# A change to a kernel

A Trainium2 kernel in raw Bass. Each change is traced through the code before it is run; then its result is given, and at the end why.

## The inputs

From the reference program:

~~~python
kernel_name = 'mk_gnn_ffn_d2_gnn_r8_d787f3'
~~~

The reference program's inputs, by name, type and shape:

~~~text
x: float32 [6250, 256]
src: int32 [106250]
dst: int32 [106250]
edge_weight: float32 [106250]
L0_ffn_Wr: float32 [256, 8]
L0_ffn_br: float32 [8]
L0_ffn_ln_g: float32 [8, 256]
L0_ffn_ln_b: float32 [8, 256]
L0_ffn_W1: float32 [8, 256, 1024]
L0_ffn_b1: float32 [8, 1024]
L0_ffn_W2: float32 [8, 1024, 256]
L0_ffn_b2: float32 [8, 256]
L1_gnn_W1: float32 [256, 256]
L1_gnn_b1: float32 [256]
L1_gnn_W2: float32 [256, 256]
L1_gnn_b2: float32 [256]
L1_gnn_gamma: float32 [256]
L1_gnn_beta: float32 [256]
L1_ffn_attention_mask: float32 [8, 1, 1, 512]
L1_ffn_wr: float32 [256, 1]
L1_ffn_br: float32 [1]
L1_ffn_w1: float32 [256, 1024]
L1_ffn_b1: float32 [1024]
L1_ffn_w2: float32 [1024, 256]
L1_ffn_b2: float32 [256]
~~~

## The kernel

This version passes the check below. Parts that the changes do not touch are left out, as marked.

~~~python
from contextlib import ExitStack
import concourse.bass as bass
from concourse import mybir
P = 128
ALU = mybir.AluOpType
ACT = mybir.ActivationFunctionType
F32 = mybir.dt.float32
BF16 = mybir.dt.bfloat16
I32 = mybir.dt.int32
I16 = mybir.dt.int16
AX = mybir.AxisListType
FAR = 1.0e6
EPS = 1.0e-5
IN_RANGE = "computed on the chip from counts, within its range for any input"
class Chain:
    def __init__(self, engine, sem):
        self.engine, self.sem, self.n, self.loop, self.k = engine, sem, 0, None, 0
    def __call__(self, instruction):
# ... lines 19 to 22 left out
        else:
            self.k += 1
            it, first, per = self.loop
            self.engine.wait_ge(self.sem, (it - first) * per + (self.n + self.k))
# ... lines 27 to 33 left out
def gnn_program(nc, x, src, dst, edge_weight, Wr, br, ln_g, ln_b, W1, b1, W2, b2,
                gW1, gb1, gW2, gb2, gamma, beta, fwr, fbr, fw1, fb1, fw2, fb2, out):
    N, D = x.shape
    E = src.shape[0]
    NE, H = W1.shape[0], W1.shape[2]
    T = -(-N // P)
    LAST = N - (T - 1) * P
    KC = D // P
    HC = H // P
    NBLK = -(-E // P)
    TAIL = E - (NBLK - 1) * P
    U = 16
# ... lines 46 to 49 left out
    NIT = -(-NIS // P)
    NIP = NIT * P
    W = D + 2
    EP = 125
    EC = E // EP
    assert EP * EC == E and EP < P
# ... lines 56 to 63 stand in the diff
    FPAD = T * P + P
    with ExitStack() as ctx:
# ... lines 66 to 71 left out
        raw = dram("edges_as_given", [NBLK, 3, P], I32)
        rec = dram("edge_blocks", [NBLK, 3, P], I32)
# ... lines 74 to 79 left out
        WORK = 4900
        SMALL = 2260
        reg_a = sb("reg_a", [P, NE * KC * H])
        reg_b = sb("reg_b", [P, NE * HC * D])
        tables = sb("tables", [P, 6 * NIP])
        work = sb("work", [P, WORK])
        small = sb("small", [P, SMALL])
        IOTA = sb("iota", [P, P])
        IDENT = sb("ident", [P, P])
        ONES = sb("ones", [P, P])
        TRI = sb("tri", [P, P])
        TRIB = sb("trib", [P, 2, P], BF16)
        PT = sb("param_t", [P, P])
        WRS = sb("wrs", [P, KC, NE])
        B2B = sb("b2_rows", [P, NE * D])
        BRB = sb("brb", [P, NE + 1])
        rows = sb("rows", [1, 3, NIP], I16)
# ... lines 97 to 109 stand in the diff
        RF = ta[:, NIP:NIP + NIT * 2 * P].rearrange("p (k a j) -> p k a j", k=NIT, a=2)
        CD = work[:, 0:NIP]
        DREL = tables[:, 0:NIP]
        WT = tables[:, NIP:2 * NIP]
        SRCI = tables[:, 2 * NIP:3 * NIP].bitcast(I32)
        SB = tables[:, 3 * NIP:4 * NIP]
        OUT_OF = tables[:, 4 * NIP:5 * NIP]
        CS = tables[:, 5 * NIP:6 * NIP]
        fw1s = tables[:, 0:KC * H].rearrange("p (c h) -> p c h", c=KC)
        fw2s = tables[:, KC * H:KC * H + HC * D].rearrange("p (c d) -> p c d", c=HC)
        ROW_D, ROW_SA, ROW_SB = range(3)
        def carve(start, *sizes):
            views, at = [], start
            for n in sizes:
                views.append(work[:, at:at + n])
                at += n
            assert at <= WORK
            return views
# ... lines 128 to 135 left out
        XR, XT, ZB = carve(0, 2 * CH * D, 2 * D, 2 * D)
        XR = XR.rearrange("p (s t d) -> p s t d", s=2, d=D)
        XT = XT.rearrange("p (s c n) -> p s c n", s=2, c=KC)
        ZB = ZB.rearrange("p (s d) -> p s d", s=2)
        TE = T * NE
        LG, PR, EQ, OHB, TOT, INC, TI = carve(0, TE, TE, TE, 2 * TE, 2 * TE, 2 * TE, 4 * T)
        A_OH = work[:, 0:4 * P]
        B_OH, C_OH = work[:, 3 * TE:3 * TE + 8 * NT], work[:, 3 * TE + 8 * NT:3 * TE + 12 * NT]
        assert 4 * P <= 2 * TE and 12 * NT <= 4 * TE
# ... lines 145 to 149 left out
        PR3, EQ3, LG3 = (a_.rearrange("p (t e) -> p t e", e=NE) for a_ in (PR, EQ, LG))
        OH1, OH2 = (OHB[:, k * TE:(k + 1) * TE].rearrange("p (t e) -> p t e", e=NE) for k in range(2))
# ... lines 152 to 163 stand in the diff
        GB1B, GB2B, GAMB, BETB, FB2B, FWRB = (tb[:, 2 * KC * D + k * D:2 * KC * D + (k + 1) * D] for k in range(6))
        FBR = BRB[:, NE:NE + 1]
        gate_t, gidx_t, sidx_t = (slot_t[:, k * (NT + 2):(k + 1) * (NT + 2)] for k in range(3))
        gidx_t, sidx_t = gidx_t.bitcast(I32), sidx_t.bitcast(I32)
# ... lines 168 to 171 left out
        BOH = sm(4 * 26).bitcast(BF16).rearrange("p (s n) -> p s n", s=4)
        STG, PIDX = sm(U).bitcast(I32), sm(U).bitcast(I32)
# ... lines 174 to 176 left out
        MV = sm(4 * T).rearrange("p (s t k) -> p s t k", s=2, k=2)
        MV6 = sm(2 * 6 * CH).rearrange("p (s t k) -> p s t k", s=2, k=6)
        SQ, RS, NB = (sm(2 * T).rearrange("p (s t) -> p s t", s=2) for _ in range(3))
        DO, DI, T1 = sm(T), sm(T), sm(T)
        EPSC, ZEROC, PCOL = sm(1), sm(1), sm(1)
# ... lines 182 to 188 left out
        VAL = sm(T)
        WV = sm(T)
        RM, PK = sm(T), sm(2 * T).rearrange("p (s t) -> p s t", s=2)
        DESC, TOFF, TLN, PB = (sm(NE) for _ in range(4))
        TLI = sm(NE).bitcast(I32)
# ... lines 194 to 199 left out
        ps = [ctx.enter_context(nc.psum_tensor(f"bank{k}", [P, 512], F32)) for k in range(8)]
        sems = {}
        def z(name):
            if name not in sems:
                sems[name] = ctx.enter_context(nc.semaphore(name))
            return sems[name]
# ... lines 206 to 209 left out
        def load_offsets(engine, row, i, most, n=4):
# ... lines 211 to 218 left out
        PE_, DVE_, SP_, ACT_ = (mybir.EngineType.PE, mybir.EngineType.DVE, mybir.EngineType.SP,
                                mybir.EngineType.Activation)
        block = ctx.enter_context(nc.Block())
        NORMS = dict(ln0=("a", 0), ln1=("a", 1), ln3=("a", 2), ln5=("a", 3), ln2=("b", 0), ln4=("b", 1))
        def norms(tag, what, c=0):
            which, before = NORMS[tag]
# ... lines 225 to 229 left out
        def rows_out(k, before, n=None):
# ... lines 231 to 234 left out
        CONST = 7
# ... lines 236 to 240 left out
        MOE = dict(tag="moe", tiles=NT, tiles_before=0, bias=4 * NE, gelu=ACT.Gelu, table=xn2_t, target=x2_t)
        FFN = dict(tag="ffn", tiles=NFT, tiles_before=NT, bias=4 * NE + NE * HC, gelu=ACT.Gelu_apprx_tanh, table=xn4_t, target=out)
        TILES_BEFORE = dict(rt=0, c1=T, c2=2 * T)
        BEFORE = dict(p1=NI, p2=2 * NI)
        def expert(engine, j):
            return nc.values_load_multi_w_load_instructions(
                etab[0:1, bass.ds(j, 1)], engines=[engine], min_val=0, max_val=NE - 1,
                skip_runtime_bounds_check_because=IN_RANGE)[1][0]
        def per_node(a_, n=NE):
            return a_.rearrange("p (t o) -> p t o", o=1).to_broadcast([P, a_.shape[1], n])
        def per_column(a_, n):
            return a_.rearrange("p (o d) -> p o d", o=1).to_broadcast([P, n, a_.shape[1]])
# ... lines 253 to 267 left out
        def _(sp):
# ... lines 269 to 277 left out
            sp.dma_start(X[0:LAST, T - 1, :], x[(T - 1) * P:N, :]).then_inc(z(f"x_in{NCH - 1}"), 16)
# ... lines 279 to 288 left out
            for a in (ln_g.rearrange("e (c p) -> (e c) p", p=P), ln_b.rearrange("e (c p) -> (e c) p", p=P),
                      b1.rearrange("e (c p) -> (e c) p", p=P), fb1.rearrange("(c p) -> c p", p=P)):
                sp.dma_start(PT[r:r + a.shape[0], :], a).then_inc(z("par_in"), 16)
                r += a.shape[0]
            sp.dma_start(WRS[:, :, :], Wr.rearrange("(c p) e -> p c e", p=P)).then_inc(z("par_in"), 16)
            sp.dma_start(B2B[:], row1(b2.rearrange("e d -> (e d)"), NE * D)).then_inc(z("par_in"), 16)
            sp.dma_start(BRB[:, 0:NE], row1(br, NE)).then_inc(z("par_in"), 16)
            sp.dma_start(FBR, row1(fbr, 1)).then_inc(z("par_in"), 16)
            message_loads(sp, SP_, 0)
# ... lines 298 to 302 left out
                    sp.wait_ge(*norms("ln2", "norm", c - 2))
                    sp.dma_start(nodes(xn2_t, c - 3), XR[:, (c - 3) % 2, :, :]).then_inc(z(f"rows_out{(c - 3) % 2}"), 16)
# ... lines 305 to 316 stand in the diff
                sp.dma_start(X[:, c * CH:(c + 1) * CH, :], nodes(x2_t, c)).then_inc(z(f"x_in{c}"), 16)
            for l, a in enumerate((gW1, gW2)):
# ... lines 319 to 330 left out
            sp.dma_start(fw1s[:, :, :], fw1.rearrange("(c p) h -> p c h", p=P)).then_inc(z("fw_in"), 16)
            sp.dma_start(fw2s[:, :, :], fw2.rearrange("(c p) d -> p c d", p=P)).then_inc(z("fw_in"), 16)
# ... lines 333 to 338 left out
            sp.dma_start(out[(T - 1) * P:N, :], X[0:LAST, T - 1, :]).then_inc(z("sum_out"), 16)
# ... lines 340 to 342 left out
            for k in range(2):
                sp.wait_ge(z(f"net_added{k}"), 16 * ((NT + NFT) // 2))
        @block.gpsimd
        def _(pool):
            g = nc.gpsimd
            ok = dict(allow_small_or_imprecise_dtypes=True)
            g.iota(IOTA[:], [[1, P]], base=0, channel_multiplier=0, **ok).then_inc(z("const"), 1)
            g.iota(J7, [[P, NIT]], base=0, channel_multiplier=1, **ok).then_inc(z("const"), 1)
            g.iota(PCOL, [[0, 1]], base=0, channel_multiplier=1, **ok).then_inc(z("const"), 1)
            g.memset(ONES[:], 1.0).then_inc(z("const"), 1)
            g.memset(IDENT[:], 0.0).then_inc(z("const"), 1)
            pool.wait_ge(z("const"), 5)
            g.affine_select(out=IDENT[:], in_=IDENT[:], compare_op=ALU.not_equal, fill=1.0, base=0,
                            pattern=[[1, P]], channel_multiplier=-1).then_inc(z("const"), 1)
            g.affine_select(out=TRI[:], in_=ONES[:], compare_op=ALU.is_gt, fill=0.0, base=0,
                            pattern=[[1, P]], channel_multiplier=-1).then_inc(z("const"), 1)
            pool.wait_ge(z("rec_in"), 9 * 16)
            pool.wait_ge(z("disorder_set"), 1)
            with pool.If(disorder(POOL_) > 0):
# ... lines 362 to 364 left out
                with pool.Fori(0, NBLK) as b_:
                    pool.dma_start(EDGE[:, :], raw[bass.ds(b_, 1), :, :].rearrange("b a j -> j (b a)"),
                                   allow_slow_non_contiguous=True).then_inc(z("fix_in"), 16)
                    pool.wait_ge(z("fix_idx"), b_ + 1)
                    pool.sem_inc(z("turn"), 1)
                    for a_ in range(3):
                        pool.wait_ge(z("const"), CONST)
# ... lines 372 to 376 left out
                    pool.wait_ge(z("fix_in"), b_ * 64 + 80)
# ... lines 378 to 384 left out
            with pool.Fori(0, NI, U) as i0:
                for u in range(U):
                    pool.wait_ge(z("m_row"), i0 + u + 1)
                    pool.wait_ge(z("m_idx"), i0 + u + 1)
                    pool.sem_inc(z("turn"), 1)
                    pool.wait_ge(z("const"), CONST)
                    g.indirect_dma_start(msgs, bass.IndirectOffsetOnAxis(ap=PIDX[:, u:u + 1], axis=0),
                                         G[:, u, :], None, bounds_check=E - 1, oob_is_err=False
                                         ).then_inc(z(f"ring_dma{u}"), 16)
# ... lines 394 to 429 stand in the diff
                        if u % 8 == 0:
                            pool.wait_ge(z(f"{tag}_stg"), i0 + u + 8)
                        if not first:
                            pool.wait_ge(z(f"{tag}_mm"), i0 + u + 1 - U)
                        if u % 8 == 0 or not first:
                            pool.sem_inc(z("turn"), 1)
                        pool.wait_ge(z("const"), CONST)
                        g.indirect_dma_start(G[:, u, 0:D], None, table,
                                             bass.IndirectOffsetOnAxis(ap=STG[:, u:u + 1], axis=0)
# ... lines 439 to 442 left out
            def chunk(c):
                w_ = slice(c * CH, (c + 1) * CH)
                return X[:, w_, :], ACC[:, w_, 0:D]
# ... lines 446 to 450 left out
            for k in range(2):
                pool.wait_ge(*rows_out(k, 0))
# ... lines 453 to 459 stand in the diff
            gathers("p1", conv1_t)
            pool.wait_ge(z("tail_in"), 8 * 16)
            pool.wait_ge(*norms("ln3", "norm", NCH))
            g.tensor_tensor(X, X, per_column(BETB, T), ALU.add).then_inc(z("beta_in"), 1)
# ... lines 464 to 467 left out
            for c in range(NCH):
                x_, h = chunk(c)
                pool.wait_ge(*norms("ln5", "norm", c + 1))
                g.tensor_tensor(h, h, per_column(GAMB, CH), ALU.mult).then_inc(z("scaled"), 1)
# ... lines 472 to 481 left out
        def _(act):
            a = nc.scalar
            astep = Chain(act, z("a_step"))
            def ln_std(tag, c, s=0):
                act.wait_ge(*norms(tag, "var", c + 1))
                a.activation(SQ[:, s, c * CH:(c + 1) * CH], MV[:, s, c * CH:(c + 1) * CH, 1], ACT.Sqrt,
                             bias=EPSC).then_inc(norms(tag, "std")[0], 1)
            def ln_apply(tag, c, src, dst_, s=0, between=None):
                act.wait_ge(*norms(tag, "scale", c + 1))
                for i in range(CH):
                    t = c * CH + i
                    ins = a.activation(dst_(i), src(i), ACT.Identity, bias=NB[:, s, t:t + 1], scale=RS[:, s, t:t + 1])
                    if between is not None:
                        between(t)
                ins.then_inc(norms(tag, "norm")[0], 1)
# ... lines 497 to 521 left out
            with act.Fori(U, NI, U) as i0:
                message_body(i0, False)
            message_loads(act, ACT_, 1)
# ... lines 525 to 527 left out
            def scale_onehots(tag, tiles, steps, value):
                for n in range(steps):
                    s, t = n // T, n % T
                    act.wait_ge(z(f"{tag}_oh"), n + 1)
                    a.activation(B_OH[:, n % 4, 0:tiles], C_OH[:, n % 4, 0:tiles], ACT.Copy, scale=IDT[:, t:t + 1])
# ... lines 533 to 555 stand in the diff
                        if not first:
                            for u in range(h, h + 8):
                                act.wait_ge(z(f"ring_dma{u}"), i0 + BEFORE[tag])
                        a.copy(STG[:, h:h + 8], SRCI[:, bass.ds(i0 + h, 8)]).then_inc(z(f"{tag}_stg"), 8)
                body(0, True)
                with act.Fori(U, NI, U) as i0:
# ... lines 562 to 624 left out
        def _(v):
            step = Chain(v, z("v_step"))
            def ln_stats(tag, c, src_, s=0):
                if c:
                    v.wait_ge(*norms(tag, "var", c))
                for i in range(CH):
                    ins = v.bn_stats(MV6[:, s, i, :], src_(i))
                step(ins)
                for i in range(CH):
                    ins = v.bn_aggr(MV[:, s, c * CH + i, :], MV6[:, s, i, :])
                ins.then_inc(norms(tag, "var")[0], 1)
# ... lines 636 to 640 left out
            def ln_scale(tag, c, s=0, extra=None):
                w_ = slice(c * CH, (c + 1) * CH)
# ... lines 643 to 649 left out
                v.scalar_tensor_tensor(n, MV[:, s, w_, 0], -1.0, r, ALU.mult, ALU.mult).then_inc(norms(tag, "scale")[0], 1)
# ... lines 651 to 657 left out
            v.engine_nop().then_inc(z("pads_set"), 1)
# ... lines 659 to 663 left out
            v.wait_ge(z("const"), 7)
            v.tensor_copy(TRIB[:, 0, :], TRI[:])
            v.tensor_scalar(TRIB[:, 1, :], TRI[:], -1.0, 1.0, ALU.mult, ALU.add)
            v.tensor_scalar(SGN, IOTA[:, 1:T], -0.5, None, ALU.add).then_inc(z("small_set"), 1)
# ... lines 668 to 684 left out
            v.engine_nop().then_inc(z("counted_d"), 1)
# ... lines 686 to 688 left out
            v.engine_nop().then_inc(z("counted_s"), 1)
# ... lines 690 to 745 left out
            v.engine_nop().then_inc(z("blocks_set"), 1)
            step(v.tensor_copy(DISORDER, ps[0][:, T + 1:T + 2]))
            v.engine_nop().then_inc(z("disorder_set"), 1)
            with v.If(disorder(DVE_) > 0):
                fix = Chain(v, z("fix_step"))
                with v.Fori(0, NBLK) as b_:
                    fix.enter(b_, 0, 9)
                    v.wait_ge(z("fix_in"), b_ * 64 + 32)
                    v.wait_ge(z("fix_rank"), b_ * 2 + 1)
# ... lines 755 to 758 left out
                    v.wait_ge(z("fix_rank"), b_ * 2 + 2)
# ... lines 760 to 770 left out
            row_out(lambda o_, i_: v.tensor_scalar(o_, i_, float(D), None, ALU.mult).then_inc(z("row_used"), 1),
                    rows[0:1, ROW_D, :])
            to_rows(ATC)
            row_out(lambda o_, i_: v.tensor_copy(o_, i_).then_inc(z("row_used"), 1), CD)
            v.wait_ge(z("totals_s"), 1)
            attributes(ps[0][:, 52:52 + T + 1], source=True)
            v.engine_nop().then_inc(z("starts_set"), 1)
            to_rows(ATB)
            row_out(lambda o_, i_: v.tensor_scalar(o_, i_, float(D + 1), None, ALU.mult).then_inc(z("row_used"), 1),
                    rows[0:1, ROW_SA, :])
            to_rows(ATK)
            row_out(lambda o_, i_: v.tensor_copy(o_, i_).then_inc(z("row_used"), 1), rows[0:1, ROW_SB, :])
            to_rows(ATC)
            row_out(lambda o_, i_: v.tensor_copy(o_, i_).then_inc(z("row_used"), 1), CS)
            v.wait_ge(z("row_used"), 10)
            v.engine_nop().then_inc(z("rows_set"), 5)
# ... lines 787 to 817 left out
            def message_body(i0, first):
                for u in range(U):
                    i = i0 + u
                    onehots(i + 1, u + 1, not (first and u < 3))
                    if u % 8 == 0:
                        if not first:
                            for w_ in range(u, u + 8):
                                v.wait_ge(z(f"ring_dma{w_}"), i0)
                        v.tensor_copy(G[:, u:u + 8, D + 1], SRCI[:, bass.ds(i, 8)]).then_inc(z("m_src"), 8)
# ... lines 827 to 840 left out
            def s_onehots(i):
                w_ = i % U
# ... lines 843 to 845 left out
                v.tensor_tensor(rel, G[:, w_:w_ + 4, D + 1], CS[:, i:i + 4], ALU.subtract).then_inc(z("s_rel"), 4)
# ... lines 847 to 863 left out
            def inv_root(tag, r, y):
                v.engine_nop().then_inc(z(f"{tag}_y"), 1)
# ... lines 866 to 868 left out
            def invert(tag, tiles, steps):
# ... lines 870 to 878 left out
                step(v.tensor_scalar(r, ps[2][:, 0:tiles], 1.0, 0.0, ALU.subtract, ALU.max))
                step(v.tensor_copy(gidx_t[:, 0:tiles], r))
                step(v.tensor_scalar(free, ps[2][:, 0:tiles], 0.0, SC[:, 0:1], ALU.is_equal, ALU.mult))
                step(v.scalar_tensor_tensor(r, ps[2][:, 0:tiles], -1.0, free, ALU.add, ALU.add))
                step(v.tensor_copy(sidx_t[:, 0:tiles], r))
                step(v.tensor_copy(gate_t[:, 0:tiles], ps[2][:, tiles:2 * tiles]))
                v.engine_nop().then_inc(z("slots"), 1)
            def places(pos, n):
                step(v.tensor_copy(TII[:, 0, 0:n, :], pos[:, 0:n, :]))
                step(v.tensor_scalar(TII[:, 1, 0:n, :], TII[:, 0, 0:n, :], P - 1, None, ALU.bitwise_and))
# ... lines 889 to 957 stand in the diff
                                    ).then_inc(z(f"{tag}_oh"), 1)
                def body(i0):
                    for u in range(U):
                        i = i0 + u
                        if u % 4 == 0:
                            offs = load_offsets(DVE_, ROW_D, i, (T - 1) * (D + 1))
# ... lines 964 to 966 left out
                        acc = ACCf[:, bass.ds(offs[u % 4], D + 1)]
# ... lines 968 to 971 left out
                v.engine_nop().then_inc(z(f"{tag}_add"), 1)
# ... lines 973 to 999 left out
            v.engine_nop().then_inc(z("logits_set"), 1)
# ... lines 1001 to 1025 left out
            step(v.tensor_copy(EXC.rearrange(et, e=NE), ps[1][:, 0:TE].rearrange("p (t e) -> p e t", e=NE)))
            step(v.memset(EQ, 1.0))
            step(v.tensor_tensor_scan(INC[:, 0:TE], EQ, EXC, 0.0, ALU.mult, ALU.add))
# ... lines 1029 to 1041 stand in the diff
            for k, oh in enumerate((OH1, OH2)):
                step(v.tensor_tensor(oh, oh, PA, ALU.mult))
                step(v.tensor_reduce(PK[:, k, :], oh, AX.X, ALU.add))
            step(v.tensor_scalar(RM, VAL, -FAR, FAR, ALU.mult, ALU.add))
            for k in range(2):
                step(v.tensor_tensor(PK[:, k, :], PK[:, k, :], RM, ALU.add))
# ... lines 1048 to 1058 stand in the diff
                if c < NCH:
                    v.wait_ge(z(f"x_in{c}"), 16 * (2 + (c == NCH - 1)))
# ... lines 1061 to 1067 left out
            v.engine_nop().then_inc(z("conv_ready"), 1)
# ... lines 1069 to 1084 left out
            v.engine_nop().then_inc(z("conv_ready"), 1)
# ... lines 1086 to 1112 left out
            def counted(ins, n=1):
                ins.then_inc(z("cnt_set"), 1)
# ... lines 1115 to 1119 left out
            THR, SIGN, KTH, NEED = (SC[:, k:k + 1] for k in range(2, 6))
            CAND, KEEP = SC[:, 6:13], SC[:, 13:20]
# ... lines 1122 to 1127 left out
            for low, bits in SEARCH:
                n = (1 << bits) - 1
                for k in range(n):
                    ins = v.tensor_scalar(CAND[:, k:k + 1].bitcast(I32), THR.bitcast(I32), (k + 1) << low, None,
                                          ALU.bitwise_or)
                step(ins)
                for k in range(n):
                    ins = v.scalar_tensor_tensor(EQ[:, T * k:T * k + T], RM, CAND[:, k:k + 1], VAL, ALU.is_ge,
# ... lines 1136 to 1145 left out
            def prefix(n):
                v.engine_nop().then_inc(z("mark_set"), 1)
# ... lines 1148 to 1172 left out
        def _(pe):
# ... lines 1174 to 1192 left out
            pe.wait_ge(z("const"), CONST)
            totals("d", 0, "d")
            pe.wait_ge(z("disorder_set"), 1)
            with pe.If(disorder(PE_) > 0):
                pe.matmul(ps[5][:, 0:T], ONES[0:1, :], ST[0:1, 0:T], start=True, stop=False, skip_group_check=True
                          ).then_inc(z("fix_rank"), 1)
                with pe.Fori(0, NBLK) as b_:
                    pe.wait_ge(z("fix_tile"), b_ + 1)
                    pe.matmul(ps[5][:, 0:T], TRIB[:, 0, :], BOH[:, 0, 0:T], start=False, stop=False,
                              skip_group_check=True).then_inc(z("fix_rank"), 1)
                    pe.wait_ge(z("fix_idx"), b_ + 1)
# ... lines 1204 to 1211 left out
            for k in range(NIT):
# ... lines 1213 to 1215 left out
                for a_ in range(3):
                    src_ = RF[:, k, a_, :] if a_ < 2 else recs[:, k, 2, :].bitcast(F32)
                    ins = pe.transpose(ps[3 + k % 2][:, a_ * P:(a_ + 1) * P], src_, IDENT[:])
                ins.then_inc(z("rec_t"), 1)
            def transpose_oh(i, j, wait_free):
# ... lines 1221 to 1223 left out
                pe.transpose(ps[j % 2][:, 0:P], OH[:, j % 4, :], IDENT[:]).then_inc(z("m_tr"), 1)
# ... lines 1225 to 1229 left out
            def rank(i, j, which, note):
                ins = pe.matmul(ps[2][:, 0:T], TRIB[:, which, :], BOH[:, j % 4, 0:T], start=False, stop=False,
                                skip_group_check=True)
                if note:
                    ins.then_inc(z("m_rank"), 1)
# ... lines 1235 to 1266 left out
            def tile_products(tag, t, width, rhs, bank, at, between=None):
                def transposes(t_):
                    if t_ >= 2:
                        pe.wait_ge(z("tile_xt"), t_ - 1 + TILES_BEFORE[tag])
                    for c in range(KC):
                        ins = pe.transpose(ps[t_ % 2][:, c * P:(c + 1) * P], ACC[:, t_, c * P:(c + 1) * P], IDENT[:])
                    ins.then_inc(z("tile_tr"), 1)
                if t == 0:
                    transposes(0)
                if t + 1 < T:
                    if between is not None:
# ... lines 1278 to 1280 left out
                for c in range(KC):
                    ins = pe.matmul(ps[bank][:, at:at + width], XT[:, t % 2, c, :], rhs(c), start=(c == 0),
# ... lines 1283 to 1356 stand in the diff
                for n in range(steps):
                    pe.wait_ge(z(f"{tag}_scaled"), n + 1)
                    pe.matmul(ps[2][:, 0:2 * tiles], A_OH[:, n % 4, :], B_OH[:, n % 4, 0:2 * tiles], start=False,
                              stop=(n == steps - 1), skip_group_check=True).then_inc(z(f"{tag}_inv"), 1)
            def item_products(tag):
                def body(i0, first):
# ... lines 1363 to 1375 left out
            pe.transpose(ps[3][:, 0:P], PT[:], IDENT[:]).then_inc(z("par_t"), 1)
            pe.wait_ge(*norms("ln1", "norm", 1))
            for t in range(T):
                def normed(t_):
                    pe.wait_ge(*norms("ln1", "norm", t_ // CH + 1))
                tile_products("rt", t, NE, lambda c: WRS[:, c, :], 2, t * NE, normed)
            pe.wait_ge(z("choice_set"), 1)
# ... lines 1383 to 1389 stand in the diff
            item_products("p1")
            pe.wait_ge(z("tail_in"), 8 * 16)
# ... lines 1392 to 1403 left out
            for n, (_, bits) in enumerate([(0, 1)] + SEARCH + [(0, 1)]):
                pe.wait_ge(z("cnt_set"), n + 1)
                w_ = (1 << bits) - 1
                pe.matmul(ps[1][:, 0:w_], ONES[:], CNTS[:, 0:w_], start=True, stop=True).then_inc(z("cnt_sum"), 1)
# ... lines 1408 to 1434 left out
~~~

## The check

Each version is built for the chip and then run in the instruction-level simulator with its race detector on. The run must end, and the outputs must be finite and agree with the reference within bounds. A version can fail by a data race, a semaphore race, a deadlock, NaN or inf, wrong values, a read of memory that it has not written, or a refusal by the build. The simulator fills memory that was never written with NaN and refuses most reads of bytes that still belong to an earlier tile. The race detector takes semaphore waits and drains, with what follows from them, as order. Queue order serves between TensorE's matmuls and transposes, except in the row-tile case below; on another engine it does not order a compute instruction's write after an earlier compute instruction's read, whatever the distance. It also counts as data races, when nothing orders them, two engines on one PSUM bank and 32-partition quadrant, reads included; two matmuls from different row tiles of one tiling mode into one bank and quadrant; and two Pool instructions in which different Q7 cores both read or both write the same 16 partitions, the cores being counted from each operand's start partition. A wait on an engine's compute instruction covers its earlier compute instructions. Most reads of SBUF or PSUM bytes last written under another tensor's name are refused, padding included.

## Change 1, to the kernel above

~~~diff
--- before.py
+++ after.py
@@ -56,8 +56,8 @@
     CH = 7
     NCH = T // CH
     assert CH * NCH == T
-    NT = (2 * N - NE) // P + NE
-    NT += NT % 2
+    PP = 2 * P
+    NT = 2 * ((2 * N - NE) // PP + NE)
     KSEL = max(1, N // 2) - 1
     NF = -(-KSEL // P)
     FLAST = KSEL - (NF - 1) * P
@@ -97,13 +97,13 @@
         etab = sb("etab", [1, NT + 4], I32)
         slot_t = sb("slot_t", [P, 3 * (NT + 2)])
         X = reg_a[:, 0:T * D].rearrange("p (t d) -> p t d", d=D)
-        w1s = reg_a[:, :].rearrange("p (e c h) -> p e c h", e=NE, c=KC)
+        W1B = [reg_a[:, k * KC * H:(k + 1) * KC * H].rearrange("p (c h) -> p c h", c=KC) for k in range(2)]
         XNf = reg_b[:, 0:T * D]
         XN = XNf.rearrange("p (t d) -> p t d", d=D)
         ACCf = reg_b[:, 0:T * (D + 1)]
         ACC = ACCf.rearrange("p (t d) -> p t d", d=D + 1)
         w2s = reg_b[:, :].rearrange("p (e c d) -> p e c d", e=NE, c=HC)
-        w1f, w2ff = reg_a[:, :], reg_b[:, :]
+        w2ff = reg_b[:, :]
         recs = reg_b[:, T * D:T * D + NIT * 3 * P].bitcast(I32).rearrange("p (k a j) -> p k a j", k=NIT, a=3)
         ta = reg_a[:, T * D:]
         DG = ta[:, 0:NIP].rearrange("p (k n) -> p k n", n=P)
@@ -152,12 +152,11 @@
         EXC, PA = TOT[:, 0:TE], TOT[:, TE:2 * TE].rearrange("p (t e) -> p t e", e=NE)
         HILO = TI[:, 0:4 * T].rearrange("p (h s t) -> p h s t", h=2, s=2)
         TII = EQ[:, 0:4 * T].bitcast(I32).rearrange("p (h s t) -> p h s t", h=2, s=2)
-        HS, HTS, GX, XE, YT, YO, NIDX = carve(0, H, H, 2 * D, 2 * D, D, 2 * D, 4)
-        HTS = HTS.rearrange("p (c n) -> p c n", c=HC)
-        GX = GX.rearrange("p (s d) -> p s d", s=2)
-        XE = XE.rearrange("p (s c n) -> p s c n", s=2, c=KC)
-        YO = YO.rearrange("p (s d) -> p s d", s=2)
-        GIDX, SIDX = NIDX[:, 0:2].bitcast(I32), NIDX[:, 2:4].bitcast(I32)
+        HTB, GX, XE, YO, HS = carve(0, HC * PP, 2 * D, KC * PP, 2 * D, D)
+        HT = [h_.rearrange("p (c n) -> p c n", c=HC) for h_ in (HTB, tables[:, 4 * NIP:4 * NIP + HC * PP])]
+        GX = GX.rearrange("p (h d) -> p h d", h=2)
+        XE = XE.rearrange("p (c n) -> p c n", c=KC)
+        YO = YO.rearrange("p (h d) -> p h d", h=2)
         tb = reg_b[:, T * (D + 1):]
         SOH = tb[:, 0:8 * P].rearrange("p (s n) -> p s n", s=8)
         gws = tb[:, 0:2 * KC * D].rearrange("p (l c d) -> p l c d", l=2, c=KC)
@@ -305,12 +304,17 @@
             sp.dma_start(x2_t[T * P:FPAD, :], X[:, 0, :]).then_inc(z("x1_out"), 16)
             sp.wait_ge(z("x1_out"), 16 * (NCH + 1))
             sp.wait_ge(*norms("ln1", "norm", NCH))
-            for e in range(NE):
-                sp.dma_start(w1s[:, e, :, :], W1[e].rearrange("(c p) h -> p c h", p=P)).then_inc(z("w1_in"), 16)
             sp.wait_ge(z("tile_mm"), T)
             sp.wait_ge(*norms("ln2", "norm", NCH))
             for e in range(NE):
                 sp.dma_start(w2s[:, e, :, :], W2[e].rearrange("(c p) d -> p c d", p=P)).then_inc(z("w2_in"), 16)
+            sp.wait_ge(z("experts_set"), 1)
+            for j in range(NT // 2):
+                e = expert(SP_, j)
+                if j >= 2:
+                    sp.wait_ge(z("net_mm1"), (j - 1) * HC)
+                sp.dma_start(W1B[j % 2], W1[bass.ds(e, 1), :, :].rearrange("o (c p) h -> p (o c) h", p=P)
+                             ).then_inc(z(f"w1_in{j % 2}"), 16)
             for k in range(2):
                 sp.wait_ge(z(f"net_added{k}"), 16 * (NT // 2))
             for c in range(NCH):
@@ -394,36 +398,29 @@
             pool.wait_ge(z("m_mm"), NI)
             g.memset(ACCf[:, ACC_CUT:], 0.0).then_inc(z("acc_zero"), 1)
             def network(tag, tiles, tiles_before, table, target, **_):
-                def gather(j, s, dynamic=True):
-                    pool.wait_ge(z("net_gidx"), j + 1 + tiles_before)
-                    if dynamic:
-                        pool.wait_ge(z("net_tr"), j - 1 + tiles_before)
-                        pool.sem_inc(z("turn"), 1)
-                    pool.wait_ge(z("const"), CONST)
-                    g.indirect_dma_start(GX[:, s, :], None, table,
-                                         bass.IndirectOffsetOnAxis(ap=GIDX[:, s:s + 1], axis=0)
-                                         ).then_inc(z(f"net_in{s}"), 16)
-                def scatter(j, s, last):
-                    pool.wait_ge(z("net_out"), j + 1 + tiles_before)
-                    if last is not None:
-                        pool.wait_ge(z(f"net_added{1 - s}"), last + tiles_before * 8)
-                    pool.sem_inc(z("turn"), 1)
-                    pool.wait_ge(z("const"), CONST)
-                    g.indirect_dma_start(target, bass.IndirectOffsetOnAxis(ap=SIDX[:, s:s + 1], axis=0),
-                                         YO[:, s, :], None, compute_op=ALU.add).then_inc(z(f"net_added{s}"), 16)
-                gather(0, 0, False)
-                gather(1, 1, False)
-                gather(2, 0)
-                gather(3, 1)
-                scatter(0, 0, None)
-                with pool.Fori(1, tiles - 4, 2) as j0:
-                    gather(j0 + 3, 0)
-                    scatter(j0, 1, j0 * 8 + 8)
-                    gather(j0 + 4, 1)
-                    scatter(j0 + 1, 0, j0 * 8 + 8)
-                scatter(tiles - 3, 1, (tiles - 2) * 8)
-                scatter(tiles - 2, 0, (tiles - 2) * 8)
-                scatter(tiles - 1, 1, tiles * 8)
+                pairs, before = tiles // 2, tiles_before // 2
+                def gather(j):
+                    if j:
+                        pool.wait_ge(z("net_tr"), j + before)
+                    for h in range(2):
+                        g.indirect_dma_start(GX[:, h, :], None, table,
+                                             bass.IndirectOffsetOnAxis(ap=gidx_t[:, 2 * j + h:2 * j + h + 1], axis=0)
+                                             ).then_inc(z(f"net_in{h}"), 16)
+                def scatter(j):
+                    for h in range(2):
+                        pool.wait_ge(z("net_out"), 2 * (j + before) + h + 1)
+                        if j or h:
+                            pool.wait_ge(z(f"net_added{1 - h}"), 16 * (j + before + h))
+                        g.indirect_dma_start(target, bass.IndirectOffsetOnAxis(
+                            ap=sidx_t[:, 2 * j + h:2 * j + h + 1], axis=0),
+                            YO[:, h, :], None, compute_op=ALU.add).then_inc(z(f"net_added{h}"), 16)
+                pool.wait_ge(z("slots"), 1 + (tag == "ffn"))
+                for j in range(min(3, pairs)):
+                    gather(j)
+                for j in range(pairs):
+                    if j + 3 < pairs:
+                        gather(j + 3)
+                    scatter(j)
             def gathers(tag, table):
                 def body(i0, first):
                     for u in range(U):
@@ -453,7 +450,7 @@
             network(**MOE)
             for k in range(2):
                 pool.wait_ge(z(f"net_added{k}"), 16 * (NT // 2))
-            pool.wait_ge(z("net_mm2"), NT)
+            pool.wait_ge(z("net_mm2"), NT // 2)
             g.memset(ACCf, 0.0).then_inc(z("acc1_zero"), 1)
             for k in range(2):
                 pool.wait_ge(*rows_out(k, 1))
@@ -533,23 +530,17 @@
                     a.activation(B_OH[:, n % 4, tiles:2 * tiles], C_OH[:, n % 4, 0:tiles], ACT.Copy, scale=value(s, t)
                                  ).then_inc(z(f"{tag}_scaled"), 1)
             def network(tag, tiles, tiles_before, bias, gelu, **_):
-                def hidden(j, e, first):
-                    act.wait_ge(z("net_htr"), j + 1 + tiles_before)
-                    if not first:
-                        act.wait_ge(z("net_mm2"), j + tiles_before)
+                pairs, before = tiles // 2, tiles_before // 2
+                act.wait_ge(z("slots"), 1 + (tag == "ffn"))
+                for j in range(pairs):
+                    e = expert(ACT_, j) if tag == "moe" else None
+                    if j >= 2:
+                        act.wait_ge(z("net_mm2"), j - 1 + before)
                     for k in range(HC):
                         col = bias + k if e is None else e * HC + (bias + k)
-                        ins = a.activation(HTS[:, k, :], ps[3 + k // 4][:, k % 4 * P:(k % 4 + 1) * P], gelu,
-                                           bias=PT[:, bass.ds(col, 1)])
-                    ins.then_inc(z("net_gelu"), 1)
-                def e_(j):
-                    return expert(ACT_, j) if tag == "moe" else None
-                act.wait_ge(z("slots"), 1 + (tag == "ffn"))
-                hidden(0, e_(0), True)
-                hidden(1, e_(1), False)
-                with act.Fori(2, tiles, 2) as j0:
-                    for s in range(2):
-                        hidden(j0 + s, e_(j0 + s), False)
+                        act.wait_ge(z("net_mm1"), (j + before) * HC + k // 2 * 2 + 2)
+                        a.activation(HT[j % 2][:, k, :], ps[1 + k // 2][:, k % 2 * PP:(k % 2 + 1) * PP], gelu,
+                                     bias=PT[:, bass.ds(col, 1)]).then_inc(z("net_gelu"), 1)
             def staging(tag):
                 def body(i0, first):
                     for h in range(0, U, 8):
@@ -889,69 +880,39 @@
                 step(v.tensor_scalar(TII[:, 0, 0:n, :], TII[:, 0, 0:n, :], 7, None, ALU.arith_shift_right))
                 step(v.tensor_copy(HILO[:, :, 0:n, :], TII[:, :, 0:n, :]))
             def network(tag, tiles, tiles_before, **_):
+                pairs, before = tiles // 2, tiles_before // 2
                 experts = tag == "moe"
-                def e_(j):
-                    return expert(DVE_, j) if experts else None
-                def stage_in(j, s, h0, first):
-                    if not first:
-                        v.wait_ge(z(f"net_in{s}"), h0 + tiles_before * 8)
-                    v.tensor_copy(GIDX[:, s:s + 1], gidx_t[:, bass.ds(j, 1)]).then_inc(z("net_gidx"), 1)
-                def normed(j, s, e):
-                    v.wait_ge(z("net_tr"), j + 1 + tiles_before)
-                    for c in range(KC):
-                        i_ = ps[0][:, c * P:(c + 1) * P]
-                        if experts:
-                            ins = v.tensor_scalar(XE[:, s, c, :], i_, PT[:, bass.ds(e * KC + c, 1)],
+                def normed(j, e):
+                    v.wait_ge(z("net_tr"), j + 1 + before)
+                    if j:
+                        v.wait_ge(z("net_mm1"), (j + before) * HC)
+                    if experts:
+                        for c in range(KC):
+                            ins = v.tensor_scalar(XE[:, c, :], ps[0][:, c * PP:(c + 1) * PP],
+                                                  PT[:, bass.ds(e * KC + c, 1)],
                                                   PT[:, bass.ds(e * KC + (NE * KC + c), 1)], ALU.mult, ALU.add)
-                        else:
-                            ins = v.tensor_copy(XE[:, s, c, :], i_)
+                    else:
+                        ins = v.tensor_copy(XE.rearrange("p c n -> p (c n)"), ps[0][:, 0:KC * PP])
                     ins.then_inc(z("net_xe"), 1)
-                def hidden(j, first):
-                    v.wait_ge(z("net_mm1"), j + 1 + tiles_before)
-                    if not first:
-                        v.wait_ge(z("net_htr"), j + tiles_before)
-                    v.tensor_copy(HS[:, 0:512], ps[1][:, 0:512])
-                    v.tensor_copy(HS[:, 512:H], ps[2][:, 0:H - 512]).then_inc(z("net_hs"), 1)
-                def result(j, s, e, h0, first):
-                    v.wait_ge(z("net_mm2"), j + 1 + tiles_before)
-                    if not first:
-                        v.wait_ge(z(f"net_added{s}"), h0 + tiles_before * 8)
-                    v.tensor_copy(SIDX[:, s:s + 1], sidx_t[:, bass.ds(j, 1)])
+                def result(j, e):
+                    v.wait_ge(z("net_mm2"), j + 1 + before)
+                    if j:
+                        for h in range(2):
+                            v.wait_ge(z(f"net_added{h}"), 16 * (j + before))
                     b_ = B2B[:, bass.ds(e * D, D)] if experts else FB2B
-                    v.tensor_tensor(YO[:, s, :], ps[5 + s][:, 0:D], b_, ALU.add).then_inc(z("net_y"), 1)
-                    v.wait_ge(z("net_y"), j + 1 + tiles_before)
-                    v.tensor_scalar(YO[:, s, :], YO[:, s, :], gate_t[:, bass.ds(j, 1)], None, ALU.mult
-                                    ).then_inc(z("net_out"), 1)
-                stage_in(0, 0, 0, True)
-                stage_in(1, 1, 0, True)
-                normed(0, 0, e_(0))
-                hidden(0, True)
-                normed(1, 1, e_(1))
-                stage_in(2, 0, 16, False)
-                hidden(1, False)
-                normed(2, 0, e_(2))
-                stage_in(3, 1, 16, False)
-                result(0, 0, e_(0), 0, True)
-                def pair(j0, first):
-                    h0 = j0 * 8
-                    hidden(j0, False)
-                    normed(j0 + 1, 1, e_(j0 + 1))
-                    stage_in(j0 + 2, 0, h0 + 16, False)
-                    result(j0 - 1, 1, e_(j0 - 1), None if first else h0 - 16, first)
-                    hidden(j0 + 1, False)
-                    normed(j0 + 2, 0, e_(j0 + 2))
-                    stage_in(j0 + 3, 1, h0 + 16, False)
-                    result(j0, 0, e_(j0), h0, False)
-                pair(2, True)
-                with v.Fori(4, tiles - 2, 2) as j0:
-                    pair(j0, False)
-                j0, h0 = tiles - 2, (tiles - 2) * 8
-                hidden(j0, False)
-                normed(j0 + 1, 1, e_(j0 + 1))
-                result(j0 - 1, 1, e_(j0 - 1), h0 - 16, False)
-                hidden(j0 + 1, False)
-                result(j0, 0, e_(j0), h0, False)
-                result(j0 + 1, 1, e_(j0 + 1), h0, False)
+                    v.tensor_tensor(YO, ps[5 + j % 2][:, :].rearrange("p (h d) -> p h d", h=2), per_column(b_, 2),
+                                    ALU.add).then_inc(z("net_y"), 1)
+                    v.wait_ge(z("net_y"), j + 1 + before)
+                    for h in range(2):
+                        v.tensor_scalar(YO[:, h, :], YO[:, h, :], gate_t[:, 2 * j + h:2 * j + h + 1], None, ALU.mult
+                                        ).then_inc(z("net_out"), 1)
+                es = {}
+                for j in range(pairs + 2):
+                    if j < pairs:
+                        es[j] = expert(DVE_, j) if experts else None
+                        normed(j, es[j])
+                    if j >= 2:
+                        result(j - 2, es.pop(j - 2))
             def item_sums(tag):
                 def onehot(i, j):
                     v.tensor_scalar(OH[:, j % 4, :], IOTA[:], DREL[:, bass.ds(i, 1)], None, ALU.is_equal
@@ -1029,13 +990,13 @@
             step(v.tensor_tensor(EXC, INC[:, 0:TE], EXC, ALU.subtract))
             end, start = INC[:, 0:TE].rearrange(et, e=NE)[:, :, T - 1], EXC.rearrange(et, e=NE)[:, :, 0]
             step(v.tensor_tensor(TLN, end, start, ALU.subtract))
-            step(v.tensor_scalar(TLN, TLN, float(P - 1), None, ALU.add))
+            step(v.tensor_scalar(TLN, TLN, float(PP - 1), None, ALU.add))
             step(v.tensor_copy(TLI, TLN))
-            step(v.tensor_scalar(TLI, TLI, 7, None, ALU.arith_shift_right))
+            step(v.tensor_scalar(TLI, TLI, 8, None, ALU.arith_shift_right))
             step(v.tensor_copy(TLN, TLI))
             step(v.tensor_tensor_scan(TOFF, ONES[:, 0:NE], TLN, 0.0, ALU.mult, ALU.add))
             step(v.tensor_tensor(TOFF, TOFF, TLN, ALU.subtract))
-            step(v.scalar_tensor_tensor(PB, TOFF, float(P), start, ALU.mult, ALU.subtract))
+            step(v.scalar_tensor_tensor(PB, TOFF, float(PP), start, ALU.mult, ALU.subtract))
             r3 = ps[0][:, 0:TE].rearrange("p (t e) -> p t e", e=NE)
             step(v.tensor_tensor(PA, r3, EXC.rearrange("p (e t) -> p t e", e=NE), ALU.add))
             step(v.tensor_tensor(PA, PA, per_column(PB, T), ALU.add))
@@ -1048,11 +1009,12 @@
             step(v.tensor_scalar(IDT, IOTA[:, 0:T], float(P), PCOL, ALU.mult, ALU.add))
             step(v.tensor_scalar(IDT, IDT, 1.0, None, ALU.add))
             places(PK, 2)
-            ef = work[:, 0:NT]
-            step(v.tensor_scalar(ef, IOTA[:, 0:NT], TOFF[:, 1:2], None, ALU.is_ge))
+            ef = work[:, 0:NT // 2]
+            step(v.tensor_scalar(ef, IOTA[:, 0:NT // 2], TOFF[:, 1:2], None, ALU.is_ge))
             for e in range(2, NE):
-                step(v.scalar_tensor_tensor(ef, IOTA[:, 0:NT], TOFF[:, e:e + 1], ef, ALU.is_ge, ALU.add))
-            step(v.tensor_copy(etab[0:1, 0:NT], ef[0:1, :]))
+                step(v.scalar_tensor_tensor(ef, IOTA[:, 0:NT // 2], TOFF[:, e:e + 1], ef, ALU.is_ge, ALU.add))
+            step(v.tensor_copy(etab[0:1, 0:NT // 2], ef[0:1, :]))
+            v.engine_nop().then_inc(z("experts_set"), 1)
             invert("moe", NT, 2 * T)
             network(**MOE)
             for c in range(NCH + 1):
@@ -1283,74 +1245,51 @@
                                     stop=(c == KC - 1))
                 ins.then_inc(z("tile_mm"), 1)
             def network(tag, tiles, tiles_before, **_):
+                pairs, before = tiles // 2, tiles_before // 2
                 experts = tag == "moe"
-                def e_(j):
-                    return expert(PE_, j) if experts else None
-                def transposes(j, s, h0, first):
-                    pe.wait_ge(z(f"net_in{s}"), h0 + tiles_before * 8)
-                    if not first:
-                        pe.wait_ge(z("net_xe"), j + tiles_before)
-                    for c in range(KC):
-                        ins = pe.transpose(ps[0][:, c * P:(c + 1) * P], GX[:, s, c * P:(c + 1) * P], IDENT[:])
+                def transposes(j):
+                    for h in range(2):
+                        pe.wait_ge(z(f"net_in{h}"), 16 * (j + 1 + before))
+                    if j:
+                        pe.wait_ge(z("net_xe"), j + before)
+                    for h in range(2):
+                        for c in range(KC):
+                            ins = pe.transpose(ps[0][:, c * PP + h * P:c * PP + (h + 1) * P],
+                                               GX[:, h, c * P:(c + 1) * P], IDENT[:])
                     ins.then_inc(z("net_tr"), 1)
-                def product1(j, s, e, first):
-                    pe.wait_ge(z("net_xe"), j + 1 + tiles_before)
-                    if not first:
-                        pe.wait_ge(z("net_hs"), j + tiles_before)
-                    for h in range(0, H, 512):
+                def product1(j):
+                    pe.wait_ge(z("net_xe"), j + 1 + before)
+                    if experts:
+                        pe.wait_ge(z(f"w1_in{j % 2}"), 16 * (j // 2 + 1))
+                    for k in range(HC):
+                        if j and k % 2 == 0:
+                            pe.wait_ge(z("net_gelu"), (j - 1 + before) * HC + k + 2)
                         for c in range(KC):
-                            w_ = (w1f[:, bass.ds(e * (KC * H) + (c * H + h), 512)] if experts
-                                  else fw1s[:, c, h:h + 512])
-                            ins = pe.matmul(ps[1 + h // 512][:, :], XE[:, s, c, :], w_, start=(c == 0),
-                                            stop=(c == KC - 1))
-                    ins.then_inc(z("net_mm1"), 1)
-                def product2(j, s, e, first):
-                    pe.wait_ge(z("net_gelu"), j + 1 + tiles_before)
-                    if not first:
-                        pe.wait_ge(z("net_y"), j - 1 + tiles_before)
-                    for k in range(HC):
-                        w_ = w2ff[:, bass.ds(e * (HC * D) + k * D, D)] if experts else fw2s[:, k, :]
-                        ins = pe.matmul(ps[5 + s][:, 0:D], HTS[:, k, :], w_, start=(k == 0), stop=(k == HC - 1))
+                            w_ = (W1B[j % 2] if experts else fw1s)[:, c, k * P:(k + 1) * P]
+                            ins = pe.matmul(ps[1 + k // 2][:, k % 2 * PP:(k % 2 + 1) * PP], w_, XE[:, c, :],
+                                            start=(c == 0), stop=(c == KC - 1))
+                        ins.then_inc(z("net_mm1"), 1)
+                def product2(j, e):
+                    pe.wait_ge(z("net_gelu"), (j + 1 + before) * HC)
+                    if j >= 2:
+                        pe.wait_ge(z("net_y"), j - 1 + before)
+                    for h in range(2):
+                        for k in range(HC):
+                            w_ = w2ff[:, bass.ds(e * (HC * D) + k * D, D)] if experts else fw2s[:, k, :]
+                            ins = pe.matmul(ps[5 + j % 2][:, h * D:(h + 1) * D], HT[j % 2][:, k, h * P:(h + 1) * P], w_,
+                                            start=(k == 0), stop=(k == HC - 1))
                     ins.then_inc(z("net_mm2"), 1)
-                def hidden_t(j, first):
-                    pe.wait_ge(z("net_hs"), j + 1 + tiles_before)
-                    if not first:
-                        pe.wait_ge(z("net_gelu"), j + tiles_before)
-                    for k in range(HC):
-                        ins = pe.transpose(ps[3 + k // 4][:, k % 4 * P:(k % 4 + 1) * P], HS[:, k * P:(k + 1) * P],
-                                           IDENT[:])
-                    ins.then_inc(z("net_htr"), 1)
                 pe.wait_ge(z("slots"), 1 + (not experts))
-                transposes(0, 0, 16, True)
-                product1(0, 0, e_(0), True)
-                transposes(1, 1, 16, False)
-                hidden_t(0, True)
-                product1(1, 1, e_(1), False)
-                transposes(2, 0, 32, False)
-                product2(0, 0, e_(0), True)
-                hidden_t(1, False)
-                def pair(j0, first):
-                    h0 = j0 * 8
-                    product1(j0, 0, e_(j0), False)
-                    transposes(j0 + 1, 1, h0 + 16, False)
-                    product2(j0 - 1, 1, e_(j0 - 1), first)
-                    hidden_t(j0, False)
-                    product1(j0 + 1, 1, e_(j0 + 1), False)
-                    transposes(j0 + 2, 0, h0 + 32, False)
-                    product2(j0, 0, e_(j0), False)
-                    hidden_t(j0 + 1, False)
-                pair(2, True)
-                with pe.Fori(4, tiles - 2, 2) as j0:
-                    pair(j0, False)
-                j0, h0 = tiles - 2, (tiles - 2) * 8
-                product1(j0, 0, e_(j0), False)
-                transposes(j0 + 1, 1, h0 + 16, False)
-                product2(j0 - 1, 1, e_(j0 - 1), False)
-                hidden_t(j0, False)
-                product1(j0 + 1, 1, e_(j0 + 1), False)
-                product2(j0, 0, e_(j0), False)
-                hidden_t(j0 + 1, False)
-                product2(j0 + 1, 1, e_(j0 + 1), False)
+                es = {}
+                transposes(0)
+                for j in range(pairs + 1):
+                    if j < pairs:
+                        es[j] = expert(PE_, j) if experts else None
+                        product1(j)
+                    if j + 1 < pairs:
+                        transposes(j + 1)
+                    if j:
+                        product2(j - 1, es.pop(j - 1))
             def inversion(tag, tiles, steps):
                 pe.matmul(ps[2][:, 0:2 * tiles], ONES[0:1, :], ZERO[0:1, 0:2 * tiles], start=True, stop=False,
                           skip_group_check=True).then_inc(z(f"{tag}_inv"), 1)
@@ -1383,7 +1322,6 @@
             pe.matmul(ps[0][:, 0:TE], TRI[:], LG, start=True, stop=True)
             pe.matmul(ps[1][:, 0:TE], ONES[:], LG, start=True, stop=True).then_inc(z("choice_rank"), 1)
             inversion("moe", NT, 2 * T)
-            pe.wait_ge(z("w1_in"), 16 * NE)
             pe.wait_ge(z("w2_in"), 16 * NE)
             network(**MOE)
             pe.wait_ge(z("conv_ready"), 1)
~~~

### Trace

1. The hunks in order.
 - Sizes: `PP = 256`; NT becomes twice the number of 256-row pairs.
 - Views: `W1B`, two slices of `reg_a`, replaces `w1s`/`w1f`. `HTB, GX, XE, YO, HS` are carved from `work`; the second `HT` sits in `tables` from `4 * NIP`.
 - SP: the resident W1 load goes. Each pair loads its expert's W1 after `experts_set`, on `w1_in0/1`.
 - Pool: gathers and scatters index `gidx_t`/`sidx_t` directly; the loop is unrolled; the `turn` increments go.
 - Pool later: `net_mm2` wait becomes `NT // 2`.
 - ACT: gelu reads banks 1 to 4 and writes `HT[j % 2]`.
 - DVE: `normed` and `result` by pair; expert table by pair.
 - DVE routing: 256-row rounding, `experts_set`.
 - PE: transposes into bank 0, product1 transposed into banks 1 to 4, product2 into banks 5 and 6; the `w1_in` wait moves.

2. Shapes. bank 0 takes `c * PP + h * P`; with KC = 2 (D = 256) that is 512 columns, one bank. `ps[5 + j % 2][:, :]` as `(h d)`, h = 2, also needs D = 256. `ps[1 + k // 2]` with banks 1 to 4 needs HC at most 8. The old `HS[:, 512:H]` from `ps[2][:, 0:H - 512]` and the two-bank HTS give H = 1024, HC = 8. Thus banks 1, 2, 3, 4 for k pairs, 5 and 6 for output, 0 for transposes. `work`: 2048 + 512 + 512 + 512 + 256 = 3840, below 4900. W1B needs 2·KC·H = 4096 of `reg_a`'s NE·KC·H, so NE at least 2 suffices.

3. Does `HT[1]` fit in `tables` and stay clear of live data? It needs HC·PP = 2048 columns from `4 * NIP`, and `tables` is 6·NIP wide, so NIP at least 1024. `fw1s` and `fw2s` already take KC·H + HC·D = 4096 columns from 0. They must end by 4·NIP, so again NIP at least 1024. NIP is the padded item count, NIT·128; the line that defines NIS is left out. RF needs `ta` = T·D onwards, and E = 125·EC; U = 16 loops suggest thousands of edges. A view slice past the end would fail at build; sizes are consistent with NIP of 1024. `OUT_OF` and `CS` lie in this area: CS is read by `s_onehots`, in conv1's or the message phase. Is CS or OUT_OF needed after the MoE network? `item_sums` uses DREL (0) and staging uses SRCI (2·NIP); CS belongs to `s_onehots`, whose comparison with `CS[:, i:i + 4]` reads G column D+1, filled in `message_body`, before the MoE. OUT_OF is added to POS to form PIDX in the message loop. After that, "p1" and "p2" use table entries 0 to 3·NIP only. The fw loads come after the last item sums. So HT[1] overwrites dead columns.

4. `work` overlaps at MoE start. `A_OH = work[:, 0:512]`, `B_OH`, `C_OH` and `ef = work[:, 0:NT // 2]`. Pool gathers into GX (2048..2559) after `slots`, which `invert` raises after its final reads of ps[2]; all inversion matmuls are then complete, so their reads of A_OH and B_OH are too. ACT's scaling of C_OH preceded them. ACT waits `slots`, PE waits `slots`. The XR rows (`xn2_t` out by SP) lie in 0..; earlier phase had same claim with GX at 2048, and the left-out lines hold `rows_out` waits for DVE's routing.

5. Routing counts. TLN = (count + 255) >> 8, TOFF by pairs, PB = TOFF·256 − start. Worst pair count: sum ceil(n_e/256) ≤ floor((2N − NE)/256) + NE, since the sum of (n_e − 1) is 2N − NE, floors sum at most that floor, plus NE. NT/2 equals it. `etab[0:1, 0:NT // 2]`, `expert(j)`, j below NT/2, ef counts e from 1 to NE−1 where TOFF ≤ j; trailing unused pairs yield NE−1, in range. Slot positions span NT tiles. `places` splits by 128, so tile 2j+h holds half h of pair j. NT grows: bounds like `3 * TE + 12 * NT` with `12 * NT <= 4 * TE` become tighter. TE = T·NE, so the need is 3·NT ≤ T·NE. `T = CH * NCH` with CH = 7, T a multiple of 7. With NE = 4 and T = 14: N about 1792, NT = 2(3580//256 + 4) = 34 at N = 1792: 102 against 56. Did the passing code meet it? Old NT = 3580//128 + 4 = 31, then 32: 96 against 56 fails. So NE is larger, or T is. PT holds 2·NE·KC + NE·HC + HC rows, at most 128: NE·12 + 8 ≤ 128 gives NE ≤ 10. With NE = 8: old 2N/128 ≈ 2T, NT ≈ 2T + 8; 3NT = 6T + 24 ≤ 8T needs T ≥ 12. New: NT ≈ 2T + 16, 6T + 48 ≤ 8T needs T ≥ 24. T = 14 with NE = 8: N up to 1792, (3584 − 8)/256 = 13, NT = 2·21 = 42; 126 against 112 fails. With T = 21: N up to 2688, 5368//256 = 20, NT = 56; 168 against 168 holds exactly.

6. Which T? `EC = E // EP` and IOTA[:, 1:T] leave it open. `ps[0][:, 52:52 + T + 1]` has T < 52; `4 * 26` for BOH with `.bitcast(BF16).rearrange(s=4)` gives 52 bf16 per slot, and only 0:T is used, so T up to 52 is foreseen. LG and `ps[0][:, 0:TE]` need T·NE ≤ 512. `reg_a` holds T·D = 256T plus ta, with size NE·2048; ta holds NIP + 2·NIP columns at least (RF ends at NIP + 256·NIT = 3·NIP). So NE·2048 ≥ 256T + 3·NIP. `reg_b` NE·2048 ≥ T·257 + tb of 2·KC·D + 6·D = 1024 + 1536 = 2560. NE = 8: 16384 ≥ 257T + 2560, T ≤ 53. The 52 spacing suggests T is near 49 (N about 6250). The SBUF sum: reg_a + reg_b + tables + 4900 + 2260 + B2B 8·256 and so on; 208 KiB is 53248 words. With NE = 8: 32768 + 7160 + 2048 + about 900 leaves about 10300, so NIP ≤ about 1700. NIT·128 with reg_a: 16384 − 12544 = 3840 ≥ 3·NIP gives NIP ≤ 1280 at T = 49. NIP must be at least 1024. Consistent. At T = 49, NE = 8, NT = 2(12500//256 + 8) = 112, then 3·112 = 336 ≤ 392 holds. Old NT: 97 + 8 = 105, 106. The B_OH width `2 * tiles` = 224 ≤ 512. `slot_t` scales with NT; IOTA 128 columns cover NT/2. About a hundred bytes of growth, though the total cannot be formed.

7. NT and FFN: `tiles=NFT` must be even with `tiles_before=NT`; the old code looped by twos, and the final wait `(NT + NFT) // 2` implies an even NFT. `before = NT // 2`.

8. W1 loads. SP waits `experts_set`, then `expert(SP_, j)` reads etab. `v.engine_nop().then_inc(z("experts_set"), 1)` follows `step(copy)`. `step` is a Chain, whose wait after each instruction is partly in left-out lines, as at `blocks_set`. The first load overwrites X in `reg_a`: X is x1, saved by `x1_out` and waited; norms ln1 finish; ACC in `reg_b` is waited through `ln2` and `tile_mm`. The old w1 load had only the first two, so the order is stronger now. j = 2 waits `net_mm1` ≥ HC = 8: all of pair 0's product1 done; (j−1)·HC covers pair j−2. PE waits `w1_in{j%2}` ≥ 16(j//2 + 1). Load j+2 cannot be issued before pair j is finished, so only one DMA per semaphore is in flight. X reload afterwards: SP waits `net_added{k}` 16·NT/2, which implies all product1 done.

9. DMA indexing across the source: `rearrange("o (c p) h -> p (o c) h")` with o of size 1 groups (o c) into one dim; steps merge. W1 slice with a register offset is DRAM, allowed. 

10. PE/DVE/ACT cycle. PE order: tr0; mm1(0), tr1, mm1(1), tr2, mm2(0), mm1(2)... DVE: normed 0, 1, 2, result 0. normed(1) waits `net_tr` 2 and `net_mm1` 8: PE tr1 waits `net_xe` 1, fine. normed(2): `net_tr` 3, `net_mm1` 16; PE mm1(1) waits gelu 0 banks, ACT needs mm1 only; good. mm2(0) waits gelu 8. mm1(2) needs `net_xe` 3, satisfied by normed(2). mm2(2) waits `net_y` 1, result 0, then Pool `net_added` for result 1. Pool: gather 0, 1, 2 then gather(3) waits `net_tr` 3, available before mm2(0), then scatter 0. No cycle.

11. Bank races. mm1(j) k even waits gelu (j−1)·HC + k + 2, both halves of that bank read. ACT k = 0 waits `net_mm1` 2, both writes of the bank done. Bank 0: tr(j) waits `net_xe` j; DVE waits `net_tr`. Bank 5 + j%2: `net_y` j−1 covers pair j−2's read. HT[j%2]: gelu j waits `net_mm2` j−1, pair j−2 done. FFN's first trips: before offsets: mm1(0) in FFN with j = 0 skips gelu waits, yet `slots` 2 comes after conv phases on every engine.

12. Pool writes GX: gather(j) waits `net_tr` j, so pair j−1 is consumed. Gathers 1 and 2 wait `net_tr` 1 and 2. `net_in{h}` has one DMA in flight. Scatter (j,0) waits `net_added1` 16(j+before), (j,1) waits `net_added0` 16(j+before+1): every scatter is serialized. For FFN j = 0, h = 0 the skipped wait was met after MoE by the explicit wait. YO: result j waits both. gate multiplies: `net_out` 2j + h + 1 is in order on DVE. The two multiplies follow `net_y` with its wait, each half disjoint.

13. The dropped `pool.wait_ge(z("const"), CONST)` and `turn`. `turn` is incremented by Pool only in the printed lines, and no printed line waits on it. Pool already waited CONST in the message loop. The direct gidx_t columns: `slots` follows the stepped copies. gidx_t is rewritten by the FFN invert; MoE gathers have completed by then through `net_added`, and DVE's gate reads are covered by its own `step` waits in between.

14. HT[1] in FFN: fw tables end at 4096 and HT[1] starts at 4·NIP, at least 4096. Staging and item sums between use SRCI and DREL, below 3·NIP. SP's fw loads precede unaffected. ACC `memset` `acc1_zero` over `reg_b` waits `net_mm2` NT//2: MoE's total is exactly pairs. gW loads in tb of `reg_b` come after SP's wait for `net_added` at its final value.

15. `per_column(b_, 2)` on `B2B[:, bass.ds(e * D, D)]`: rearrange, then broadcast, DVE with PSUM and SBUF inputs, legal. YO written as [P, 2, D]; the PSUM view likewise. ACT's free size is 256, ps index static, bias column dynamic as before. The es dictionaries hold up to three expert registers on DVE and two on PE across unrolled code; values loaded per j, 56 pairs. Register pressure is bounded by how the allocator frees, which no printed line settles; product1 no longer uses e on PE.

16. Weighing: no order is missing in the printed lines. The riskiest new access is W1 reload into `W1B[j % 2]`, closed by `sp.wait_ge(z("net_mm1"), (j - 1) * HC)`; next is HT[1] over OUT_OF/CS, closed by those columns' last use in the message phase. The residual doubts are registers held by the unrolled expert loads and sizes in left-out lines. The forecast is a pass.

Verdict before the run: it passes the check (chance of passing: 66 in 100).

### Result

The version passed the check. It also gave the right result on a Trainium2 chip.

## Why change 1 passed

A near version failed with a data race:

~~~text
PsumBankConflict: PSUM bank conflict (core 0): Activation READ(bank1) and the earlier PE WRITE(bank1) both use PSUM bank 1, partitions 0-31, and nothing orders them: the earlier instruction is PE instruction #4799 and engine Activation is only synchronized with PE instructions through #4791.
Prior Instruction I-29466 :  PE Matmult out=[dt.float32@bank1_set+256:[[512, 128], [1, 256]]] in=[dt.float32@work_set+2816:[[4900, 128], [1, 256]], dt.float32@reg_a_set+1536:[[16384, 128], [1, 128]]] start_tensor_calc=False stop_tensor_calc=True tile_size=(128, 128) tile_position=(0, 0)  update:S[net_mm1]++1
[cut]
~~~

From that version to this one:

~~~diff
--- before.py
+++ after.py
@@ -539,6 +539,6 @@
                     for k in range(HC):
                         col = bias + k if e is None else e * HC + (bias + k)
-                        act.wait_ge(z("net_mm1"), (j + before) * HC + k + 1)
-                        a.activation(HT[j % 2][:, k, :], ps[1 + k % 4][:, k // 4 * PP:(k // 4 + 1) * PP], gelu,
+                        act.wait_ge(z("net_mm1"), (j + before) * HC + k // 2 * 2 + 2)
+                        a.activation(HT[j % 2][:, k, :], ps[1 + k // 2][:, k % 2 * PP:(k % 2 + 1) * PP], gelu,
                                      bias=PT[:, bass.ds(col, 1)]).then_inc(z("net_gelu"), 1)
             def staging(tag):
@@ -1263,9 +1263,9 @@
                         pe.wait_ge(z(f"w1_in{j % 2}"), 16 * (j // 2 + 1))
                     for k in range(HC):
-                        if j:
-                            pe.wait_ge(z("net_gelu"), (j - 1 + before) * HC + k + 1)
+                        if j and k % 2 == 0:
+                            pe.wait_ge(z("net_gelu"), (j - 1 + before) * HC + k + 2)
                         for c in range(KC):
                             w_ = (W1B[j % 2] if experts else fw1s)[:, c, k * P:(k + 1) * P]
-                            ins = pe.matmul(ps[1 + k % 4][:, k // 4 * PP:(k // 4 + 1) * PP], w_, XE[:, c, :],
+                            ins = pe.matmul(ps[1 + k // 2][:, k % 2 * PP:(k % 2 + 1) * PP], w_, XE[:, c, :],
                                             start=(c == 0), stop=(c == KC - 1))
                         ins.then_inc(z("net_mm1"), 1)
~~~

It holds because each gelu bank has one user at a time. `ps[1 + k // 2]` puts `k` = 0 and 1 into bank 1, and ACT waits `(j + before) * HC + k // 2 * 2 + 2`, so both halves are written before either is read. PE returns to that bank only in the next pair, after `(j - 1 + before) * HC + k + 2` gelus, that is after both reads.

The near version used `ps[1 + k % 4]`, so `k` = 0 and 4 shared bank 1, while ACT's wait for `k` = 0 was met after `k` = 0 alone. The message fits. The matmul writes `bank1_set+256`, the half of `k` = 4, from `reg_a_set+1536` = 1024 + 4·128, the `c` = 1 weights of `k` = 4. With two matmuls per `k`, #4791 ends `k` = 0 and #4799 is eight later, ending `k` = 4. Nothing orders that write against ACT's read of the other half.

The deciding rule is in the message and in the Trainium skill's PSUM page: two engines may not use one bank and quadrant at once, even at disjoint columns. On a chip the near version is not run.

The trace in hindsight. The forecast was right. Step 11 decided it: it quotes gelu `(j−1)·HC + k + 2`, "both halves of that bank read", and `net_mm1` 2.

Step 6 is false in "leaves about 10300, so NIP ≤ about 1700": the sum omits `rows`, `[1, 3, NIP]` I16, which takes 1.5·NIP words. Even from 10300 words, dividing by 7.5 gives about 1370, still above 1280.

Steps 5 and 6 guess T; the message's width 16384 of `reg_a` agrees with NE = 8. Step 3 rests on left-out lines for the last use of `CS` and `OUT_OF`. The result settles that the build found registers (step 15) and space, and that the overwritten columns did no harm in this run. Step 16 names the W1 reload as riskiest; the near run failed at the banks.

To carry over. When a change packs two matmul outputs into one PSUM bank and quadrant, check that each read by another engine is ordered against every write to that bank, not only its own half: either the reader waits for the write, or the writer waits for the read.
